# A change to a kernel

A Trainium2 kernel in Tile for eight cores. Each change is traced through the code before it is run; then its result is given, and at the end why.

## The inputs

From the reference program:

~~~python
kernel_name = 'mk_adaln_d1_jaxref_r8_75536b'
~~~

The reference program's inputs, by name, type and shape, before any split over the cores:

~~~text
L0_attn_hidden_states: bfloat16 [8, 256, 256]
L0_attn_wq: bfloat16 [256, 2048]
L0_attn_wk: bfloat16 [256, 512]
L0_attn_wv: bfloat16 [256, 512]
L0_attn_wo: bfloat16 [2048, 256]
L0_attn_query_scale: bfloat16 [128]
L0_attn_key_scale: bfloat16 [128]
L0_ffn_Wg: bfloat16 [8, 256, 256]
L0_ffn_Wu: bfloat16 [8, 256, 256]
L0_ffn_Wd: bfloat16 [8, 256, 256]
L0_ffn_Ga: bfloat16 [2, 256, 64]
L0_ffn_Gb: bfloat16 [2, 64, 256]
L0_ffn_Ua: bfloat16 [2, 256, 64]
L0_ffn_Ub: bfloat16 [2, 64, 256]
L0_ffn_Da: bfloat16 [2, 256, 64]
L0_ffn_Db: bfloat16 [2, 64, 256]
L0_ffn_Wr: bfloat16 [256, 8]
L0_ffn_temperature: bfloat16 [1]
L0_c: bfloat16 [8, 256]
L0_wmod: bfloat16 [256, 1536]
~~~

## The kernel

This version passes the check below.

~~~python
import math
import ml_dtypes
import numpy as np
import concourse.bass as bass
from concourse import mybir
from concourse.libnrt import PhysicalAddress, get_dma_mask_from_physical, logical_to_physical_core_id
BF = mybir.dt.bfloat16
FH = mybir.dt.float16
F32 = mybir.dt.float32
U32 = mybir.dt.uint32
A = mybir.AluOpType
AF = mybir.ActivationFunctionType
AX = mybir.AxisListType
ORDER = """
bn1 silu0 bn0 expw ba1 ba0 csh rsa csl csb_ mp.a rsb mr.a m1.a idb x32_ xh1 xh0 pT1 qkg_ pT0 hT1 hT0 A.k xl_ A.q01 raw.k cnt_ pwv_ sq.k m2.k A.q00
wvT_ raw.q01 red.k px_ sqa.q01 m1.q01 pow.k A.q11 m1.k m2.q01 ad.q01 raw.q11 M.0 pow.q01 eps.k rn.k sqa.q11 m1.q11 m2.q11 ad.q11 eps.q01 rn.q01 hb1
raw.q00 pow.q11 ad.k rp.ga sq.q00 m1.q00 A.q10 qn.k eps.q11 re.ga rn.q11 Me.0 rs.ga Av raw.q10 rt.ga ru.ga red.q00 M.1 sqa.q10 qn.q11 m2.q10 m1.q10
pow.q00 C.k ad.q10 Me.1 ev C.q11 m2.q00 T.k pow.q10 eps.q00 rn.q00 ad.q00 T.q11 pw.1 hb2 eps.q10 w16.1 S.12 rn.q10 wrf_ S.13 th.12 qn.q10 U.1 ex.12
mp.b pw.0 mr.b base.1 th.13 pm.12 C.q10 m1.b U.0 w16.0 T.q10 ex.13 mk.12 S.11 qn.q01 pv1.12 pm.13 th.11 S.10 rc1.12 dv1.12 pv0.12 ex.11 mk.13 rc0.12
C.q01 dv0.12 qn.q00 th.10 T.q01 pa.12 pm.11 S.03 ex.10 pv0.13 mk.11 aT.12 S.02 pm.10 base.0 th.03 pv0.11 rc0.13 dv0.13 wo.12 rc0.11 ex.03 pv1.11
dv0.11 mk.10 rc1.11 C.q00 dv1.11 th.02 pm.03 pv0.10 ex.02 T.q00 mk.03 rc0.10 pa.11 dv0.10 S.00 aT.11 pm.02 pv1.10 th.00 wo.11 mk.02 rc1.10 dv1.10
pv0.03 ex.00 pa.10 rc0.03 dv0.03 S.01 aT.10 pm.00 pv1.03 th.01 wo.10 rc1.03 mk.00 dv1.03 pv1.02 ex.01 pa.03 rc1.02 dv1.02 aT.03 pm.01 pv0.00 silu_warm
pv1.00 rc0.00 mk.01 dv0.00 wo.03 rc1.00 pv1.13 dv1.00 rc1.13 pv0.02 dv1.13 rc0.02 pv1.01 dv0.02 rc1.01 pa.02 dv1.01 aT.02 pa.13 wo.02 aT.13 pa.00
pv0.01 aT.00 wo.13 rc0.01 dv0.01 wo.00 x1a.1 pa.01 x1b.1 rp.gb aT.01 bn.1 re.gb wo.01 ba.1 rs.1 rs.gb x1a.0 xn.1 x1b.0 tp.1 bn.0 ba.0 h2f.1 rs.0 rt.gb
pl.1 h2.1 ru.gb tl.1 gu2.1 u.1 xn.0 inh.1 ua.1 ub.1 z1.1 rup.1 fb.1 tp.0 f2.1 mx.1 si2.1 ix.1 ixf.1 la.1 ma.1 mb.1 gu1.1 h2f.0 l1.1 mu2.1 h2.0 mc.1
la.0 fs.1 z2.1 si1.1 fz.1 gu0.1 w0.1 ws.1 l1.0 no.1 fd.1 fm.1 w1.1 mu1.1 pl.0 fr.1 gu0.0 tl.0 wt.1 u.0 inh.0 si0.1 z1.0 z2.0 ua.0 ub.0 mu0.1 rup.0
pb0.1 si0.0 fb.0 gu1.0 mx.0 fs.0 ix.0 wb0.1 f2.0 mu0.0 pb1.1 we0.1 si1.0 gu2.0 we1.1 wb1.1 ixf.0 mb.0 fz.0 w0.0 we2.1 dn0.1 si2.0 ws.0 no.0 ld.1 fd.0
fm.0 dn2.1 fr.0 dl.1 ma.0 mc.0 db.1 w1.0 dn1.1 wt.0 mu1.0 pb1.0 pb0.0 mu2.0 wb1.0 gu3.1 wb0.0 we2.0 we0.0 gu3.0 si3.1 we1.0 mu3.1 ld.0 si3.0 dn0.0
we3.1 dl.0 mu3.0 dn3.1 dn1.0 we3.0 y1.1 dn2.0 y2.1 db.0 dn3.0 send.1 y1.0 y2.0 send.0
"""
def input_shard_spec():
    return {
        "L0_attn_hidden_states": (("core_a", "core_b", "hbm"), None, None),
        "L0_c": (("core_a", "core_b", "hbm"), None),
    }
def _tables():
    S, D, W = 256, 128, 128
    half = D // 2
    inv = 1.0 / 10000.0 ** (np.arange(half, dtype=np.float32) / half)
    ang = np.outer(np.arange(S, dtype=np.float32), inv)
    cos = np.concatenate([np.cos(ang), np.cos(ang)], -1)
    sin = np.concatenate([np.sin(ang), -np.sin(ang)], -1)
    tok = lambda t: t.reshape(2, 128, D).transpose(1, 0, 2).reshape(128, 2 * D)
    pos = np.arange(S)
    win = (np.abs(pos[:, None] - pos[None, :]) <= W).astype(np.float32)
    cnt = win.sum(-1)
    winp = win.reshape(2, 128, S).transpose(1, 0, 2).reshape(128, 2 * S)
    h = np.concatenate([tok(cos), tok(sin), np.eye(128, dtype=np.float32), winp], 1).astype(np.float16)
    f = np.concatenate(
        [
            np.broadcast_to(1.0 / cnt, (128, S)),
            (1.0 / cnt).reshape(2, 128).T,
            cnt.reshape(2, 128).T,
            np.broadcast_to(np.arange(8), (128, 8)),
            np.eye(128),
        ],
        1,
    ).astype(np.float32)
    return h, f
def kernel(tc, ins, outs):
    nc = tc.nc
    v, s, g_, pe, sp = nc.vector, nc.scalar, nc.gpsimd, nc.tensor, nc.sync
    out = outs[0]
    tab_h, tab_f = _tables()
    d_h = nc.inline_tensor(tab_h, name="tab_h")
    d_f = nc.inline_tensor(tab_f, name="tab_f")
    i = {k[3:]: a for k, a in ins.items()}
    import contextlib
    es = contextlib.ExitStack()
    with es:
        wp = es.enter_context(tc.sbuf_pool(name="w", bufs=1))
        cp = es.enter_context(tc.sbuf_pool(name="c", bufs=1))
        rp = es.enter_context(tc.sbuf_pool(name="r", bufs=2))
        ps = es.enter_context(tc.psum_pool(name="ps", bufs=1))
        def big(name):
            return ps.tile([128, 1024], F32, name=name, tag="big", bufs=2)
        def mid(name, dt=F32):
            return ps.tile([128, 512 if dt == F32 else 1024], dt, name=name, tag="mid", bufs=2)
        warm = wp.tile([128, 1], F32, name="warm")
        v.memset(warm[:], 0.0)
        c_sb = wp.tile([128, 2], BF, name="c_sb")
        wk = wp.tile([128, 2, 512], BF, name="wk")
        tf = wp.tile([128, 396], F32, name="tf")
        qks = wp.tile([128, 2], BF, name="qks")
        x_sb = wp.tile([128, 2, 256], BF, name="x_sb")
        wmod_v = i["wmod"].rearrange("(p k) n -> p k n", k=2)
        wmod = wp.tile([128, 2, 1536], BF, name="wmod")
        th = wp.tile([128, 1152], FH, name="th")
        with tc.manual_schedule():
            s.dma_start(out=c_sb[:], in_=i["c"][0].rearrange("(p k) -> p k", k=2))
            s.dma_start(out=wk[:], in_=i["attn_wk"].rearrange("(k p) n -> p k n", p=128))
            s.activation(warm[:], warm[:], AF.Silu)
            sp.dma_start(out=x_sb[:], in_=i["attn_hidden_states"][0].rearrange("(t p) e -> p t e", p=128))
            sp.dma_start(out=wmod[:, :, 0:512], in_=wmod_v[:, :, 0:512])
            sp.dma_start(out=th[:, 0:640], in_=d_h[:, 0:640])
            sp.dma_start(out=qks[:, 0:1], in_=i["attn_query_scale"].rearrange("(p o) -> p o", o=1))
            sp.dma_start(out=qks[:, 1:2], in_=i["attn_key_scale"].rearrange("(p o) -> p o", o=1))
        wq = wp.tile([128, 2, 2048], BF, name="wq")
        wq_v = i["attn_wq"].rearrange("(k p) n -> p k n", p=128)
        wv = wp.tile([128, 2, 512], BF, name="wv")
        sp.dma_start(out=wq[:, :, 0:1024], in_=wq_v[:, :, 0:1024])
        sp.dma_start(out=wv[:], in_=i["attn_wv"].rearrange("(k p) n -> p k n", p=128))
        sp.dma_start(out=th[:, 640:1152], in_=d_h[:, 640:1152])
        sp.dma_start(out=tf[:], in_=d_f[:, :])
        sp.dma_start(out=wq[:, :, 1024:2048], in_=wq_v[:, :, 1024:2048])
        wo = wp.tile([128, 16, 256], BF, name="wo")
        sp.dma_start(out=wo[:], in_=i["attn_wo"].rearrange("(h p) n -> p h n", p=128))
        sp.dma_start(out=wmod[:, :, 512:1536], in_=wmod_v[:, :, 512:1536])
        wr = wp.tile([128, 2, 8], BF, name="wr")
        sp.dma_start(out=wr[:], in_=i["ffn_Wr"].rearrange("(k p) e -> p k e", p=128))
        temp = wp.tile([128, 1], BF, name="temp")
        sp.dma_start(out=temp[:], in_=i["ffn_temperature"].rearrange("(o p) -> o p", o=1).to_broadcast([128, 1]))
        wg = wp.tile([128, 8, 2, 256], BF, name="wg")
        wu = wp.tile([128, 8, 2, 256], BF, name="wu")
        wd = wp.tile([128, 8, 2, 256], BF, name="wd")
        gu_a = wp.tile([128, 2, 2, 128], BF, name="gu_a")
        gu_b = wp.tile([128, 2, 256], BF, name="gu_b")
        d_a = wp.tile([128, 2, 2, 64], BF, name="d_a")
        d_b = wp.tile([128, 256], BF, name="d_b")
        ev = lambda n: i[n].rearrange("e (k p) f -> p e k f", p=128)
        for lo, hi in ((0, 4), (4, 8)):
            for w_t, nm in ((wg, "ffn_Wg"), (wu, "ffn_Wu"), (wd, "ffn_Wd")):
                sp.dma_start(out=w_t[:, lo:hi], in_=ev(nm)[:, lo:hi])
        for e in range(2):
            sp.dma_start(out=gu_a[:, e, :, 0:64], in_=ev("ffn_Ga")[:, e])
            sp.dma_start(out=gu_a[:, e, :, 64:128], in_=ev("ffn_Ua")[:, e])
        sp.dma_start(out=gu_b[0:64], in_=i["ffn_Gb"].rearrange("e r f -> r e f"))
        sp.dma_start(out=gu_b[64:128], in_=i["ffn_Ub"].rearrange("e r f -> r e f"))
        for e in range(2):
            sp.dma_start(out=d_a[:, e], in_=ev("ffn_Da")[:, e])
        sp.dma_start(out=d_b[:], in_=i["ffn_Db"].rearrange("e r d -> (e r) d"))
        cos_t = th[:, 0:256].rearrange("p (t d) -> p t d", t=2)
        sin_t = th[:, 256:512].rearrange("p (t d) -> p t d", t=2)
        idh = th[:, 512:640]
        win = th[:, 640:1152].rearrange("p (k q) -> p k q", k=2)
        r0_row = tf[:, 0:256]
        r0_col = tf[:, 256:258]
        cnt_col = tf[:, 258:260]
        iota8 = tf[:, 260:268]
        idf = tf[:, 268:396]
        idb = wp.tile([128, 128], BF, name="idb")
        half_c = wp.tile([128, 8], F32, name="half_c")
        v.memset(half_c[:], 0.5)
        nhalf_c = wp.tile([128, 2], F32, name="nhalf_c")
        v.memset(nhalf_c[:], -0.5)
        u_bias = wp.tile([128, 1], F32, name="u_bias")
        v.memset(u_bias[:], (0.5 - 1.0 / math.e) / 0.6)
        T = {}
        def task(f):
            T[f.__name__] = f
            return f
        def reg(name, f):
            T[name] = f
        cs = cp.tile([128, 2], F32, name="cs")
        cs_hl = cp.tile([128, 2, 2], BF, name="cs_hl")
        reg("silu0", lambda: s.activation(cs[:], c_sb[:], AF.Silu))
        reg("expw", lambda: s.activation(warm[:], warm[:], AF.Exp))
        reg("csh", lambda: v.tensor_copy(cs_hl[:, :, 0], cs[:]))
        reg("csl", lambda: v.tensor_tensor(cs_hl[:, :, 1], cs[:], cs_hl[:, :, 0], op=A.subtract))
        reg("idb", lambda: v.tensor_copy(idb[:], idh))
        def mod_cols(cols, name):
            n = len(cols)
            pm = mid("pm_" + name)
            for j, c0 in enumerate(cols):
                for k in range(2):
                    pe.matmul(pm[:, 2 * j : 2 * j + 2], wmod[:, k, c0 : c0 + 128], cs_hl[:, k, :], start=(k == 0), stop=(k == 1), skip_group_check=True)
            return pm
        def mod_cols2(pm, m):
            n = m.shape[1]
            v.tensor_reduce(m[:], pm[:, 0 : 2 * n].rearrange("p (n h) -> p n h", h=2), axis=AX.X, op=A.add)
        mA = cp.tile([128, 4], F32, name="mA")
        mB = cp.tile([128, 4], F32, name="mB")
        pm_ = {}
        def mod_tasks(n, m, cols):
            def p():
                pm_[n] = mod_cols(cols, n)
            reg("mp." + n, p)
            reg("mr." + n, lambda: mod_cols2(pm_[n], m))
            reg("m1." + n, lambda: v.tensor_scalar(m[:, 2:4], m[:, 2:4], 1.0, None, op0=A.add))
        mod_tasks("a", mA, [0, 128, 256, 384])
        mod_tasks("b", mB, [768, 896, 1024, 1152])
        mv1 = cp.tile([128, 2, 2], F32, name="mv1")
        st1 = cp.tile([128, 2, 6], F32, name="st1")
        rs1 = cp.tile([128, 2], F32, name="rs1")
        xh = cp.tile([128, 2, 256], FH, name="xh")
        hT = cp.tile([128, 2, 256], FH, name="hT")
        pT_ = {}
        for t in range(2):
            reg("bn%d" % t, lambda t=t: v.bn_stats(st1[:, t], x_sb[:, t]))
            reg("ba%d" % t, lambda t=t: v.bn_aggr(mv1[:, t], st1[:, t]))
            reg("xh%d" % t, lambda t=t: v.tensor_scalar(xh[:, t], x_sb[:, t], mv1[:, t, 0:1], rs1[:, t : t + 1], op0=A.subtract, op1=A.mult))
        reg("rsa", lambda: g_.tensor_scalar(rs1[:], mv1[:, :, 1], 1e-5, None, op0=A.add))
        reg("rsb", lambda: g_.tensor_tensor(rs1[:], rs1[:], nhalf_c[:, 0:2], op=A.pow))
        def pT(k):
            pT_[k] = mid("pTx", FH)
            for t in range(2):
                pe.transpose(pT_[k][:, t * 128 : t * 128 + 128], xh[:, t, k * 128 : k * 128 + 128], idh)
        reg("pT0", lambda: pT(0))
        reg("pT1", lambda: pT(1))
        reg("hT0", lambda: s.activation(hT[:, 0], pT_[0][:, 0:256], AF.Identity, bias=mA[:, 0:1], scale=mA[:, 2:3]))
        reg("hT1", lambda: v.tensor_scalar(hT[:, 1], pT_[1][:, 0:256], mA[:, 3:4], mA[:, 1:2], op0=A.mult, op1=A.add))
        x32 = cp.tile([128, 2, 256], F32, name="x32")
        xl = cp.tile([128, 2, 256], FH, name="xl")
        @task
        def x32_():
            for t in range(2):
                g_.tensor_scalar(x32[:, t], x_sb[:, t], mv1[:, t, 0:1], rs1[:, t : t + 1], op0=A.subtract, op1=A.mult)
        @task
        def xl_():
            g_.tensor_tensor(xl[:], x32[:], xh[:], op=A.subtract)
        qk_g = cp.tile([128, 1], F32, name="qk_g")
        cs_b = cp.tile([128, 4, 128], BF, name="cs_b")
        @task
        def qkg_():
            v.tensor_tensor(qk_g[:], qks[:, 0:1], qks[:, 1:2], op=A.mult)
        @task
        def csb_():
            v.tensor_copy(cs_b[:], cs_hl[:].rearrange("p k h -> p (k h)")[:, :, None].to_broadcast([128, 4, 128]))
        b_, raw_, sq_, m1_, m2_, ss_, nr_, rn_, qn_, pq_, T_ = ({} for _ in range(11))
        def chunk(c):
            cos8 = cos_t[:, :, None, :].to_broadcast([128, 2, 4, 128]) if c == "k" else cos_t[:, int(c[1])][:, None, :].to_broadcast([128, 8, 128])
            sin8 = sin_t[:, :, None, :].to_broadcast([128, 2, 4, 128]) if c == "k" else sin_t[:, int(c[1])][:, None, :].to_broadcast([128, 8, 128])
            shp = (lambda a: a[:].rearrange("p (t h) d -> p t h d", t=2)) if c == "k" else (lambda a: a[:])
            def A_():
                b = big("b_" + c)
                for n in range(2):
                    t = n if c == "k" else int(c[1])
                    w_ap = wk if c == "k" else wq[:, :, (2 * int(c[2]) + n) * 512 : (2 * int(c[2]) + n) * 512 + 512]
                    for k in range(2):
                        pe.matmul(b[:, n * 512 : n * 512 + 512], hT[:, k, t * 128 : t * 128 + 128], w_ap[:, k], start=(k == 0), stop=(k == 1))
                b_[c] = b
            def raw():
                raw_[c] = rp.tile([128, 8, 128], FH, name="raw", bufs=3)
                s.activation(raw_[c][:].rearrange("p h d -> p (h d)"), b_[c][:], AF.Copy)
            def sq():
                sq_[c] = rp.tile([128, 8, 128], F32, name="sq", bufs=3)
                s.activation(sq_[c][:], raw_[c][:], AF.Square)
            def sqa():
                j_ = rp.tile([128, 8, 128], BF, name="sqj", bufs=2)
                ss_[c] = rp.tile([128, 8], F32, name="ss", bufs=3)
                for h in range(8):
                    s.activation(j_[:, h], raw_[c][:, h], AF.Square, accum_out=ss_[c][:, h : h + 1])
            def m1():
                m1_[c] = rp.tile([128, 8, 128], FH, name="m1", bufs=3)
                v.tensor_tensor(shp(m1_[c]), shp(raw_[c]), cos8, op=A.mult)
            def m2():
                m2_[c] = rp.tile([128, 8, 128], FH, name="m2", bufs=3)
                v.tensor_tensor(shp(m2_[c]), shp(raw_[c]), sin8, op=A.mult)
            def ad():
                f1, f2 = m1_[c], m2_[c]
                v.tensor_tensor(f1[:, :, 0:64], f1[:, :, 0:64], f2[:, :, 64:128], op=A.add)
                v.tensor_tensor(f1[:, :, 64:128], f1[:, :, 64:128], f2[:, :, 0:64], op=A.add)
            def red():
                ss_[c] = rp.tile([128, 8], F32, name="ss", bufs=3)
                v.tensor_reduce(ss_[c][:], sq_[c][:], axis=AX.X, op=A.add)
            def pow_():
                nr_[c] = rp.tile([128, 8], F32, name="nr", bufs=3)
                g_.tensor_tensor(nr_[c][:], ss_[c][:], half_c[:], op=A.pow)
            def eps():
                v.tensor_scalar(nr_[c][:], nr_[c][:], 1e-6, None, op0=A.add)
            def rn():
                rn_[c] = rp.tile([128, 8], F32, name="rn", bufs=3)
                v.reciprocal(rn_[c][:], nr_[c][:])
            def qn():
                qn_[c] = rp.tile([128, 8, 128], FH, name="qn", bufs=3)
                g_.tensor_tensor(qn_[c][:], m1_[c][:], rn_[c][:][:, :, None].to_broadcast([128, 8, 128]), op=A.mult)
            def qnv():
                qn_[c] = rp.tile([128, 8, 128], FH, name="qn", bufs=3)
                for h in range(8):
                    v.tensor_scalar(qn_[c][:, h], m1_[c][:, h], rn_[c][:, h : h + 1], None, op0=A.mult)
            def C_():
                pq_[c] = mid("pq_" + c, FH)
                for h in range(8):
                    pe.transpose(pq_[c][:, h * 128 : h * 128 + 128], qn_[c][:, h, :], idh)
            def T__():
                T_[c] = cp.tile([128, 8, 128], FH, name="T_" + c)
                of = T_[c][:].rearrange("p h q -> p (h q)")
                if c == "k":
                    s.activation(of, pq_[c][:], AF.Copy, scale=qk_g[:])
                else:
                    v.tensor_copy(of, pq_[c][:])
            def Ta():
                T_[c] = cp.tile([128, 8, 128], FH, name="T_" + c)
                s.activation(T_[c][:].rearrange("p h q -> p (h q)"), pq_[c][:], AF.Copy)
            for nm, f in (("A", A_), ("raw", raw), ("sq", sq), ("sqa", sqa), ("m1", m1), ("m2", m2), ("ad", ad), ("red", red), ("pow", pow_), ("eps", eps), ("rn", rn), ("qn", qn), ("qnv", qnv), ("C", C_), ("T", T__), ("Ta", Ta)):
                reg(nm + "." + c, f)
        for c in ("k", "q00", "q01", "q10", "q11"):
            chunk(c)
        v1 = cp.tile([128, 2, 4, 130], FH, name="v1")
        w16 = cp.tile([128, 2, 4, 130], FH, name="w16")
        base = cp.tile([128, 2, 4, 128], F32, name="base")
        pw_ = {}
        @task
        def cnt_():
            g_.memset(v1[:, :, :, 128:129], 1.0)
            for t in range(2):
                g_.tensor_copy(w16[:, t, :, 128:129], cnt_col[:, t : t + 1][:, :, None].to_broadcast([128, 4, 1]))
        @task
        def Av():
            b = big("b_v")
            for t in range(2):
                for k in range(2):
                    pe.matmul(b[:, t * 512 : t * 512 + 512], hT[:, k, t * 128 : t * 128 + 128], wv[:, k], start=(k == 0), stop=(k == 1))
            b_["v"] = b
        @task
        def ev():
            s.activation(v1[:, :, :, 0:128], b_["v"][:].rearrange("p (t h d) -> p t h d", t=2, h=4), AF.Copy)
        def win_sum(t):
            def pw():
                pw_[t] = mid("pw%d" % t)
                for k in range(2):
                    pe.matmul(pw_[t][:], win[:, k, t * 128 : t * 128 + 128], v1[:, k, :, 0:128], start=(k == 0), stop=(k == 1))
            def w16f():
                s.activation(w16[:, t, :, 0:128], pw_[t][:].rearrange("p (h d) -> p h d", h=4), AF.Copy)
            def basef():
                g_.tensor_scalar(base[:, t], w16[:, t, :, 0:128], r0_col[:, t : t + 1], None, op0=A.mult)
            reg("pw.%d" % t, pw)
            reg("w16.%d" % t, w16f)
            reg("base.%d" % t, basef)
        win_sum(0)
        win_sum(1)
        hb = cp.tile([128, 2, 256], F32, name="hb")
        wvT = cp.tile([128, 4, 256], BF, name="wvT")
        M32 = cp.tile([128, 2, 256], F32, name="M32")
        pu_ = {}
        @task
        def px_():
            px = pu_["px"] = mid("px")
            for e in range(2):
                n = 0
                for src in (xh, xl):
                    for k in range(2):
                        pe.matmul(px[:, e * 256 : e * 256 + 256], src[:, k, e * 128 : e * 128 + 128], win[:, k, :], start=(n == 0), stop=(n == 3))
                        n += 1
        @task
        def hb1():
            v.tensor_tensor(hb[:], pu_["px"][:].rearrange("p (e q) -> p e q", e=2), r0_row[:, None, :].to_broadcast([128, 2, 256]), op=A.mult)
        @task
        def hb2():
            for e in range(2):
                g_.tensor_scalar(hb[:, e], hb[:, e], mA[:, 2 + e : 3 + e], mA[:, e : e + 1], op0=A.mult, op1=A.add)
        @task
        def pwv_():
            p = pu_["pwv"] = mid("pwv", BF)
            for k in range(2):
                for h in range(4):
                    pe.transpose(p[:, h * 256 + k * 128 : h * 256 + k * 128 + 128], wv[:, k, h * 128 : h * 128 + 128], idb[:])
        @task
        def wvT_():
            v.tensor_copy(wvT[:].rearrange("p h e -> p (h e)"), pu_["pwv"][:])
        def m_half(e):
            def M():
                pu_[e] = mid("pM")
                for h in range(16):
                    pe.matmul(pu_[e][:, 0:256], wvT[:, h // 4, e * 128 : e * 128 + 128], wo[:, h, :], start=(h == 0), stop=(h == 15))
            def Me():
                s.activation(M32[:, e], pu_[e][:, 0:256], AF.Copy)
            reg("M.%d" % e, M)
            reg("Me.%d" % e, Me)
        m_half(0)
        m_half(1)
        row = {}
        def mod_row(c0, name):
            def p():
                pm = pu_[name] = mid("pr_" + name)
                for k in range(2):
                    for h in range(2):
                        pe.matmul(pm[:, 0:256], cs_b[:, 2 * k + h, :], wmod[:, k, c0 : c0 + 256], start=(k == 0 and h == 0), stop=(k == 1 and h == 1))
            r = row[name] = cp.tile([128, 256], F32, name="row_" + name)
            sg = cp.tile([128, 256], F32, name="sg_" + name)
            ab = cp.tile([128, 256], F32, name="ab_" + name)
            reg("rp." + name, p)
            reg("re." + name, lambda: s.activation(ab[:], pu_[name][:, 0:256], AF.Abs))
            reg("rs." + name, lambda: v.tensor_scalar(sg[:], pu_[name][:, 0:256], 0.0, 2.0, op0=A.is_ge, op1=A.mult))
            reg("rt." + name, lambda: v.tensor_scalar(sg[:], sg[:], -1.0, None, op0=A.add))
            reg("ru." + name, lambda: v.scalar_tensor_tensor(r[:], ab[:], 0.25, sg[:], op0=A.max, op1=A.mult))
        mod_row(512, "ga")
        mod_row(1280, "gb")
        rt = cp.tile([128, 1], F32, name="rt")
        wrf = cp.tile([128, 2, 8], F32, name="wrf")
        @task
        def wrf_():
            v.reciprocal(rt[:], temp[:])
            v.tensor_scalar(wrf[:], wr[:], rt[:], None, op0=A.mult)
        acc_, S_, t_, e_, p_, pv_, rsm_, dev_, pa_, aT_ = ({} for _ in range(10))
        def tok_tile(t):
            def U():
                acc_[t] = ps.tile([128, 512], F32, name="acc%d" % t, tag="acc", bufs=2)
                for e in range(2):
                    pe.matmul(acc_[t][:, 0:256], hb[:, e, t * 128 : t * 128 + 128], M32[:, e, :], start=(e == 0), stop=False, skip_group_check=True)
            reg("U.%d" % t, U)
        def unit(t, g):
            u = "%d%d" % (t, g)
            nq = "q%d%d" % (t, g // 2)
            def S():
                S_[u] = big("S")
                for k in range(2):
                    pe.matmul(S_[u][:, k * 512 : k * 512 + 512], T_["k"][:, k * 4 + g, :], T_[nq][:, (g % 2) * 4 : (g % 2) * 4 + 4, :], start=True, stop=True)
            def th_():
                t_[u] = rp.tile([128, 1024], F32, name="t32", bufs=2)
                s.activation(t_[u][:], S_[u][:], AF.Tanh, scale=1.0 / (50.0 * math.sqrt(128.0)))
            def ex():
                e_[u] = rp.tile([128, 1024], F32, name="e32", bufs=2)
                s.activation(e_[u][:], t_[u][:], AF.Exp, scale=50.0)
            def pm():
                p_[u] = rp.tile([128, 2, 4, 128], FH, name="p16", bufs=3)
                v.tensor_scalar(p_[u][:].rearrange("p k h q -> p (k h q)"), e_[u][:], -1.0, None, op0=A.add)
            def mk():
                k = 1 - t
                a = p_[u][:, k]
                g_.affine_select(a, a, pattern=[[0, 4], [-1 if t else 1, 128]], compare_op=A.is_ge, fill=0.0, base=0, channel_multiplier=1 if t else -1)
            def pv(x):
                p = pv_[u, x] = mid("pv")
                pvv = p[:, 0:258].rearrange("p (h d) -> p h d", h=2)
                pe.matmul(pvv, idh, w16[:, t, g, 0:129][:, None, :].to_broadcast([128, 2, 129]), start=True, stop=False, skip_group_check=True)
                for k in (t, 1 - t):
                    for h in range(2):
                        pe.matmul(pvv[:, h, :], p_[u][:, k, 2 * x + h, :], v1[:, k, g, 0:129], start=False, stop=(k == 1 - t), skip_group_check=True)
            def rc(x):
                rsm_[u, x] = rp.tile([128, 2], F32, name="rsm", bufs=4)
                v.reciprocal(rsm_[u, x][:], pv_[u, x][:, 0:258].rearrange("p (h d) -> p h d", h=2)[:, :, 128])
            def dv(x):
                if u not in dev_:
                    dev_[u] = rp.tile([128, 4, 128], FH, name="dev", bufs=3)
                pvv = pv_[u, x][:, 0:258].rearrange("p (h d) -> p h d", h=2)
                for h in range(2):
                    v.scalar_tensor_tensor(dev_[u][:, 2 * x + h, :], pvv[:, h, 0:128], rsm_[u, x][:, h : h + 1], base[:, t, g, :], op0=A.mult, op1=A.subtract)
            def pa():
                pa_[u] = mid("pa", FH)
                for h in range(4):
                    pe.transpose(pa_[u][:, h * 128 : h * 128 + 128], dev_[u][:, h, :], idh)
            def aT():
                aT_[u] = rp.tile([128, 4, 128], FH, name="aT", bufs=3)
                s.activation(aT_[u][:].rearrange("p h q -> p (h q)"), pa_[u][:, 0:512], AF.Copy)
            def aTv():
                aT_[u] = rp.tile([128, 4, 128], FH, name="aT", bufs=3)
                v.tensor_copy(aT_[u][:].rearrange("p h q -> p (h q)"), pa_[u][:, 0:512])
            def wo_():
                for h in range(4):
                    pe.matmul(acc_[t][:, 0:256], aT_[u][:, h, :], wo[:, g * 4 + h, :], start=False, stop=(g == 3 and h == 3), skip_group_check=True)
            for nm, f in (("S", S), ("th", th_), ("ex", ex), ("pm", pm), ("mk", mk), ("pa", pa), ("aT", aT), ("aTv", aTv), ("wo", wo_)):
                reg(nm + "." + u, f)
            for x in range(2):
                reg("pv%d.%s" % (x, u), lambda x=x: pv(x))
                reg("rc%d.%s" % (x, u), lambda x=x: rc(x))
                reg("dv%d.%s" % (x, u), lambda x=x: dv(x))
        for t in range(2):
            tok_tile(t)
            for g in range(4):
                unit(t, g)
        LOW, CEN = 0.5 - math.log(4.0 / 3.0), 1.0 / math.e
        def tail(t):
            sm = lambda n, w=8, dt=F32: cp.tile([128, w], dt, name="%s_%d" % (n, t))
            x1 = sm("x1", 256)
            st, mv, rs = sm("st", 6), sm("mv", 2), sm("rs", 1)
            xn = sm("xn", 256)
            h2 = cp.tile([128, 2, 128], BF, name="h2_%d" % t)
            h2f = cp.tile([128, 2, 128], F32, name="h2f_%d" % t)
            D = {}
            R = lambda n, f: reg("%s.%d" % (n, t), f)
            cols = lambda k: (mB[:, k : k + 1], mB[:, 2 + k : 3 + k])
            R("x1a", lambda: v.tensor_tensor(x1[:], acc_[t][:, 0:256], row["ga"][:], op=A.mult))
            R("x1b", lambda: v.tensor_tensor(x1[:], x1[:], x_sb[:, t], op=A.add))
            R("bn", lambda: v.bn_stats(st[:], x1[:]))
            R("ba", lambda: v.bn_aggr(mv[:], st[:]))
            def rs_():
                g_.tensor_scalar(rs[:], mv[:, 1:2], 1e-5, None, op0=A.add)
                g_.tensor_tensor(rs[:], rs[:], nhalf_c[:, 0:1], op=A.pow)
            R("rs", rs_)
            R("xn", lambda: v.tensor_scalar(xn[:], x1[:], mv[:, 0:1], rs[:], op0=A.subtract, op1=A.mult))
            def tp():
                D["p"] = mid("pT2")
                for k in range(2):
                    pe.transpose(D["p"][:, k * 128 : k * 128 + 128], xn[:, k * 128 : k * 128 + 128], idf)
            R("tp", tp)
            def h2f_():
                for k in range(2):
                    b, sc = cols(k)
                    v.tensor_scalar(h2f[:, k], D["p"][:, k * 128 : k * 128 + 128], sc, b, op0=A.mult, op1=A.add)
            R("h2f", h2f_)
            R("h2", lambda: s.activation(h2[:], h2f[:], AF.Copy))
            def pl():
                D["l"] = mid("pl")
                for k in range(2):
                    pe.matmul(D["l"][:, 0:8], h2f[:, k], wrf[:, k, :], start=(k == 0), stop=(k == 1))
            R("pl", pl)
            tl, u, inh, z, ua, rup, fb, mx, fz, f2, w0, ixf, ma, mb = (sm(n) for n in ("tl", "u", "inh", "z", "ua", "rup", "fb", "mx", "fz", "f2", "w0", "ixf", "ma", "mb"))
            ix = sm("ix", 8, U32)
            ws, no, fs = sm("ws", 1), sm("no", 1), sm("fs", 1)
            wtb = sm("wtb", 8, BF)
            R("tl", lambda: s.activation(tl[:], D["l"][:, 0:8], AF.Tanh, scale=0.5))
            R("u", lambda: s.activation(u[:], tl[:], AF.Tanh, scale=0.5 / 0.6, bias=u_bias[:]))
            R("inh", lambda: v.tensor_scalar(inh[:], tl[:], 0.5, 0.5, op0=A.mult, op1=A.add))
            R("z1", lambda: v.tensor_scalar(z[:], inh[:], LOW, None, op0=A.is_ge))
            R("z2", lambda: v.scalar_tensor_tensor(z[:], inh[:], 0.5, z[:], op0=A.is_le, op1=A.mult))
            R("ua", lambda: v.scalar_tensor_tensor(ua[:], u[:], -1.0, u[:], op0=A.mult, op1=A.max))
            R("ub", lambda: v.tensor_scalar(ua[:], ua[:], 1.0, None, op0=A.add))
            R("rup", lambda: v.reciprocal(rup[:], ua[:]))
            R("fb", lambda: v.tensor_scalar(fb[:], rup[:], 2.0, -1.0, op0=A.mult, op1=A.add))
            R("mx", lambda: v.max(mx[:], fb[:]))
            R("fz", lambda: v.tensor_tensor(fz[:], fb[:], z[:], op=A.mult))
            R("f2", lambda: v.tensor_tensor(f2[:], fb[:], fb[:], op=A.mult))
            R("ix", lambda: v.max_index(ix[:], mx[:], fb[:]))
            R("w0", lambda: v.tensor_tensor(w0[:], f2[:], fz[:], op=A.mult))
            R("ixf", lambda: v.tensor_copy(ixf[:, 0:2], ix[:, 0:2]))
            R("ws", lambda: v.tensor_reduce(ws[:], w0[:], axis=AX.X, op=A.add))
            R("ma", lambda: v.scalar_tensor_tensor(ma[:], iota8, ixf[:, 0:1], fb[:], op0=A.is_equal, op1=A.mult))
            R("mb", lambda: v.scalar_tensor_tensor(mb[:], iota8, ixf[:, 1:2], fb[:], op0=A.is_equal, op1=A.mult))
            R("no", lambda: v.tensor_scalar(no[:], ws[:], 1e-8, None, op0=A.is_lt))
            R("fs", lambda: v.tensor_tensor(fs[:], mx[:, 0:1], mx[:, 1:2], op=A.add))
            R("mc", lambda: v.tensor_tensor(ma[:], ma[:], mb[:], op=A.add))
            R("fd", lambda: v.scalar_tensor_tensor(fs[:], fs[:], no[:], ws[:], op0=A.mult, op1=A.add))
            R("w1", lambda: v.scalar_tensor_tensor(w0[:], ma[:], no[:], w0[:], op0=A.mult, op1=A.add))
            R("fm", lambda: v.tensor_scalar(fs[:], fs[:], 1e-8, None, op0=A.max))
            R("fr", lambda: v.reciprocal(fs[:], fs[:]))
            R("wt", lambda: v.tensor_scalar(wtb[:], w0[:], fs[:], None, op0=A.mult))
            wb = cp.tile([128, 8, 128], BF, name="wb_%d" % t)
            def pb(q):
                D["b", q] = mid("pb")
                for e in range(4):
                    n = q * 4 + e
                    pe.matmul(D["b", q][:, e * 128 : e * 128 + 128], wtb[:, n : n + 1].to_broadcast([128, 128]), idb[:], start=(e == 0), stop=True, skip_group_check=True)
            for q in range(2):
                R("pb%d" % q, lambda q=q: pb(q))
                R("wb%d" % q, lambda q=q: s.activation(wb[:, q * 4 : q * 4 + 4, :].rearrange("p e q -> p (e q)"), D["b", q][:], AF.Copy))
            l1 = [cp.tile([128, 128], BF, name="l1_%d%d" % (t, e)) for e in range(2)]
            dl = cp.tile([128, 128], BF, name="dl_%d" % t)
            sg_, m_ = {}, {}
            def la():
                D["la"] = mid("pl1")
                for e in range(2):
                    for k in range(2):
                        pe.matmul(D["la"][:, e * 128 : e * 128 + 128], gu_a[:, e, k, :], h2[:, k, :], start=(k == 0), stop=(k == 1))
            R("la", la)
            def l1f():
                for e in range(2):
                    s.activation(l1[e][:], D["la"][:, e * 128 : e * 128 + 128], AF.Copy)
            R("l1", l1f)
            def gu(p):
                b = D["gu", p] = big("ffn")
                for half, wt_, lr in ((0, wg, slice(0, 64)), (1, wu, slice(64, 128))):
                    for n in range(2):
                        e = 2 * p + n
                        for ft in range(2):
                            c0 = half * 512 + n * 256 + ft * 128
                            fs_ = slice(ft * 128, ft * 128 + 128)
                            for k in range(2):
                                pe.matmul(b[:, c0 : c0 + 128], wt_[:, e, k, fs_], h2[:, k, :], start=(k == 0), stop=(k == 1 and p > 0))
                            if p == 0:
                                pe.matmul(b[:, c0 : c0 + 128], gu_b[lr, e, fs_], l1[e][lr, :], start=False, stop=True)
            def si(p):
                sg_[p] = rp.tile([128, 512], BF, name="sgate", bufs=3)
                s.activation(sg_[p][:], D["gu", p][:, 0:512], AF.Silu)
            def mu(p):
                m_[p] = cp.tile([128, 2, 2, 128], BF, name="mid_%d%d" % (t, p))
                v.tensor_tensor(m_[p][:].rearrange("p e f q -> p (e f q)"), D["gu", p][:, 512:1024], sg_[p][:], op=A.mult)
            def we(p):
                v.tensor_tensor(m_[p][:], m_[p][:], wb[:, 2 * p : 2 * p + 2, :][:, :, None, :].to_broadcast([128, 2, 2, 128]), op=A.mult)
            def dn(p):
                if p == 0:
                    D["acc"] = ps.tile([128, 512], F32, name="accF%d" % t, tag="acc", bufs=2)
                for n in range(2):
                    for ft in range(2):
                        pe.matmul(D["acc"][:, 0:256], m_[p][:, n, ft, :], wd[:, 2 * p + n, ft, :], start=(p == 0 and n == 0 and ft == 0), stop=(p == 3 and n == 1 and ft == 1), skip_group_check=True)
            for p in range(4):
                R("gu%d" % p, lambda p=p: gu(p))
                R("si%d" % p, lambda p=p: si(p))
                R("mu%d" % p, lambda p=p: mu(p))
                R("we%d" % p, lambda p=p: we(p))
                R("dn%d" % p, lambda p=p: dn(p))
            def ld():
                D["ld"] = mid("pl2")
                for e in range(2):
                    rows = slice(64 * e, 64 * e + 64)
                    for ft in range(2):
                        pe.matmul(D["ld"][rows, 0:128], d_a[:, e, ft, :], m_[0][:, e, ft, :], start=(ft == 0), stop=(ft == 1), skip_group_check=True)
            R("ld", ld)
            R("dl", lambda: s.activation(dl[:], D["ld"][:, 0:128], AF.Copy))
            R("db", lambda: pe.matmul(D["acc"][:, 0:256], dl[:], d_b[:], start=False, stop=False, skip_group_check=True))
            y = sm("y", 256)
            R("y1", lambda: v.tensor_tensor(y[:], D["acc"][:, 0:256], row["gb"][:], op=A.mult))
            R("y2", lambda: v.tensor_tensor(yo[:, t], y[:], x1[:], op=A.add))
        yo = cp.tile([128, 2, 256], BF, name="yo")
        tail(0)
        tail(1)
        reg("silu_warm", lambda: s.activation(warm[:], warm[:], AF.Silu))
        got = [cp.tile([128, 7, 256], BF, name="got%d" % t) for t in range(2)]
        out_v = out.rearrange("r (t p) e -> t p r e", p=128)
        def send(cc, t):
            for arm in tc.SwitchCoreId([mybir.EngineType.Pool, mybir.EngineType.SP]):
                first = arm.logical - arm.logical % 8
                phys = [logical_to_physical_core_id(first + r, arm.node_id_4) for r in range(8)]
                rank = arm.logical % 8
                if rank == 0:
                    if t == 0:
                        cc.wait_entry_barrier(synchronizes=[got[0][:], got[1][:]])
                    sp.dma_start(out=out_v[t, :, 0], in_=yo[:, t])
                    n = sum(get_dma_mask_from_physical(phys[r], phys[0]).bit_count() for r in range(1, 8))
                    cc.wait_inc(cc.sems[t], n, acquire=[got[t][:]])
                    sp.dma_start(out=out_v[t, :, 1:8], in_=got[t][:])
                else:
                    to = PhysicalAddress.from_phys(phys[0], node_id=arm.node_id_4)
                    cc.remote_dma(
                        got[t][:, rank - 1],
                        yo[:, t],
                        remote_sem=cc.sems[t],
                        pid=to.pnc,
                        routing_id=to.rid,
                        dma_engine_mask=get_dma_mask_from_physical(phys[rank], phys[0]),
                    )
        with tc.collective(replica_groups=[list(range(8))], shared_outs=[got[0][:], got[1][:]], sems=2) as cc:
            reg("send.0", lambda: send(cc, 0))
            reg("send.1", lambda: send(cc, 1))
            with tc.manual_schedule():
                for n in ORDER.split():
                    T[n]()
~~~

## The check

Each version is built for the chip and then run in the instruction-level simulator with its race detector on. The run must end, and the outputs must be finite and agree with the reference within bounds. A version can fail by a data race, a semaphore race, a deadlock, NaN or inf, wrong values, a read of memory that it has not written, or a refusal by the build. The simulator fills memory that was never written with NaN and refuses most reads of bytes that still belong to an earlier tile. Tile gives a tile its slot at its first write; tiles of one tag take their slots in the order in which the code first writes them, while other ready work may be reordered; a deadlock over slots is found when the kernel is built.

## Change 1, to the kernel above

~~~diff
--- before.py
+++ after.py
@@ -12,21 +12,21 @@
 AF = mybir.ActivationFunctionType
 AX = mybir.AxisListType
 ORDER = """
-bn1 silu0 bn0 expw ba1 ba0 csh rsa csl csb_ mp.a rsb mr.a m1.a idb x32_ xh1 xh0 pT1 qkg_ pT0 hT1 hT0 A.k xl_ A.q01 raw.k cnt_ pwv_ sq.k m2.k A.q00
-wvT_ raw.q01 red.k px_ sqa.q01 m1.q01 pow.k A.q11 m1.k m2.q01 ad.q01 raw.q11 M.0 pow.q01 eps.k rn.k sqa.q11 m1.q11 m2.q11 ad.q11 eps.q01 rn.q01 hb1
-raw.q00 pow.q11 ad.k rp.ga sq.q00 m1.q00 A.q10 qn.k eps.q11 re.ga rn.q11 Me.0 rs.ga Av raw.q10 rt.ga ru.ga red.q00 M.1 sqa.q10 qn.q11 m2.q10 m1.q10
-pow.q00 C.k ad.q10 Me.1 ev C.q11 m2.q00 T.k pow.q10 eps.q00 rn.q00 ad.q00 T.q11 pw.1 hb2 eps.q10 w16.1 S.12 rn.q10 wrf_ S.13 th.12 qn.q10 U.1 ex.12
-mp.b pw.0 mr.b base.1 th.13 pm.12 C.q10 m1.b U.0 w16.0 T.q10 ex.13 mk.12 S.11 qn.q01 pv1.12 pm.13 th.11 S.10 rc1.12 dv1.12 pv0.12 ex.11 mk.13 rc0.12
-C.q01 dv0.12 qn.q00 th.10 T.q01 pa.12 pm.11 S.03 ex.10 pv0.13 mk.11 aT.12 S.02 pm.10 base.0 th.03 pv0.11 rc0.13 dv0.13 wo.12 rc0.11 ex.03 pv1.11
-dv0.11 mk.10 rc1.11 C.q00 dv1.11 th.02 pm.03 pv0.10 ex.02 T.q00 mk.03 rc0.10 pa.11 dv0.10 S.00 aT.11 pm.02 pv1.10 th.00 wo.11 mk.02 rc1.10 dv1.10
-pv0.03 ex.00 pa.10 rc0.03 dv0.03 S.01 aT.10 pm.00 pv1.03 th.01 wo.10 rc1.03 mk.00 dv1.03 pv1.02 ex.01 pa.03 rc1.02 dv1.02 aT.03 pm.01 pv0.00 silu_warm
-pv1.00 rc0.00 mk.01 dv0.00 wo.03 rc1.00 pv1.13 dv1.00 rc1.13 pv0.02 dv1.13 rc0.02 pv1.01 dv0.02 rc1.01 pa.02 dv1.01 aT.02 pa.13 wo.02 aT.13 pa.00
-pv0.01 aT.00 wo.13 rc0.01 dv0.01 wo.00 x1a.1 pa.01 x1b.1 rp.gb aT.01 bn.1 re.gb wo.01 ba.1 rs.1 rs.gb x1a.0 xn.1 x1b.0 tp.1 bn.0 ba.0 h2f.1 rs.0 rt.gb
-pl.1 h2.1 ru.gb tl.1 gu2.1 u.1 xn.0 inh.1 ua.1 ub.1 z1.1 rup.1 fb.1 tp.0 f2.1 mx.1 si2.1 ix.1 ixf.1 la.1 ma.1 mb.1 gu1.1 h2f.0 l1.1 mu2.1 h2.0 mc.1
-la.0 fs.1 z2.1 si1.1 fz.1 gu0.1 w0.1 ws.1 l1.0 no.1 fd.1 fm.1 w1.1 mu1.1 pl.0 fr.1 gu0.0 tl.0 wt.1 u.0 inh.0 si0.1 z1.0 z2.0 ua.0 ub.0 mu0.1 rup.0
-pb0.1 si0.0 fb.0 gu1.0 mx.0 fs.0 ix.0 wb0.1 f2.0 mu0.0 pb1.1 we0.1 si1.0 gu2.0 we1.1 wb1.1 ixf.0 mb.0 fz.0 w0.0 we2.1 dn0.1 si2.0 ws.0 no.0 ld.1 fd.0
-fm.0 dn2.1 fr.0 dl.1 ma.0 mc.0 db.1 w1.0 dn1.1 wt.0 mu1.0 pb1.0 pb0.0 mu2.0 wb1.0 gu3.1 wb0.0 we2.0 we0.0 gu3.0 si3.1 we1.0 mu3.1 ld.0 si3.0 dn0.0
-we3.1 dl.0 mu3.0 dn3.1 dn1.0 we3.0 y1.1 dn2.0 y2.1 db.0 dn3.0 send.1 y1.0 y2.0 send.0
+pe_warm bn1 bn0 silu0 ba0 ba1 expw csh rsa csl csb_ rsb pe_wfree mp.a idb mr.a x32_ xh0 xh1 qkg_ m1.a pT0 pT1 hT0 hT1 A.k xl_ raw.k sq.k m2.k A.q01
+m1.k red.k A.q00 raw.q01 cnt_ ad.k pow.k px_ raw.q00 m1.q01 m2.q01 sq.q01 A.q10 hb1 sq.q00 red.q01 Av hb2 raw.q10 red.q00 pwv_ pow.q01 ev A.q11 eps.k
+rn.k wvT_ sqa.q10 pow.q00 pw.1 eps.q01 rn.q01 ad.q01 M.0 m2.q00 qn.q01 eps.q00 rn.q00 w16.1 m1.q00 raw.q11 qnv.k pw.0 Me.0 pow.q10 m1.q11 w16.0 C.q01
+sqa.q11 m2.q11 M.1 T.q01 base.0 eps.q10 rn.q10 ad.q11 ad.q00 pow.q11 C.k Me.1 m1.q10 rp.ga T.k wrf_ U.1 m2.q10 qn.q00 re.ga eps.q11 rn.q11 rs.ga S.02
+ad.q10 S.03 th.02 rt.ga mp.b qn.q11 ru.ga C.q00 mr.b th.03 m1.b rp.gb T.q00 U.0 re.gb ex.03 rs.gb qn.q10 S.01 rt.gb ru.gb ex.02 C.q11 pm.03 S.00 T.q11
+th.01 mk.03 C.q10 pm.02 base.1 th.00 pv1.03 T.q10 S.13 rc1.03 ex.00 dv1.03 pv0.03 mk.02 S.10 rc0.03 dv0.03 th.13 pv0.02 pm.00 pv1.02 ex.01 rc0.02 S.11
+mk.00 dv0.02 rc1.02 th.11 dv1.02 pv1.00 rc1.00 pa.02 dv1.00 ex.11 aTv.02 pv0.00 pm.01 ex.13 pa.03 wo.02 rc0.00 mk.01 dv0.00 th.10 aTv.03 pa.00 pm.11
+pv0.01 aT.00 pm.13 S.12 mk.11 ex.10 pv1.01 rc0.01 mk.13 dv0.01 wo.00 th.12 rc1.01 pm.10 pv1.13 dv1.01 wo.03 mk.10 ex.12 rc1.13 pa.01 dv1.13 aT.01
+pm.12 pv0.10 silu_warm pv0.11 rc0.10 mk.12 dv0.10 wo.01 rc0.11 pv1.11 dv0.11 rc1.11 pv1.10 dv1.11 rc1.10 pv0.13 dv1.10 rc0.13 pa.10 dv0.13 aT.10 x1a.0
+pa.13 x1b.0 pv1.12 aT.13 bn.0 wo.10 rc1.12 ba.0 dv1.12 pv0.12 rs.0 pa.11 rc0.12 dv0.12 wo.13 aT.11 xn.0 pa.12 tp.0 aT.12 wo.11 h2f.0 wo.12 h2.0 pl.0
+x1a.1 la.0 tl.0 gu1.0 u.0 inh.0 l1.0 z1.0 z2.0 x1b.1 bn.1 gu0.0 si1.0 ba.1 ua.0 rs.1 ub.0 rup.0 mu1.0 xn.1 gu2.0 fb.0 si0.0 mx.0 fz.0 f2.0 fs.0 ix.0
+w0.0 mu0.0 tp.1 si2.0 ws.0 gu3.0 no.0 h2f.1 fd.0 mu2.0 h2.1 pl.1 fm.0 si3.0 fr.0 ixf.0 gu2.1 mb.0 ma.0 tl.1 u.1 mc.0 mu3.0 la.1 w1.0 si2.1 inh.1 gu3.1
+wt.0 ua.1 z1.1 l1.1 z2.1 mu2.1 pb0.0 ub.1 si3.1 rup.1 gu0.1 fb.1 f2.1 wb0.0 mx.1 fz.1 fs.1 ix.1 ixf.1 ma.1 mb.1 we0.0 mc.1 we1.0 pb1.0 si0.1 ld.0 w0.1
+ws.1 dn0.0 wb1.0 no.1 w1.1 fd.1 dl.0 dn1.0 fm.1 we3.0 fr.1 db.0 wt.1 dn3.0 we2.0 mu0.1 pb0.1 dn2.0 mu3.1 wb0.1 pb1.1 we0.1 gu1.1 wb1.1 y1.0 y2.0 we3.1
+dn0.1 send.0 si1.1 we2.1 ld.1 mu1.1 dn2.1 dl.1 db.1 we1.1 dn3.1 dn1.1 y1.1 y2.1 send.1
 """
 def input_shard_spec():
     return {
@@ -78,6 +78,8 @@
             return ps.tile([128, 512 if dt == F32 else 1024], dt, name=name, tag="mid", bufs=2)
         warm = wp.tile([128, 1], F32, name="warm")
         v.memset(warm[:], 0.0)
+        idle = wp.tile([128, 512], BF, name="idle")
+        v.memset(idle[:], 0.0)
         c_sb = wp.tile([128, 2], BF, name="c_sb")
         wk = wp.tile([128, 2, 512], BF, name="wk")
         tf = wp.tile([128, 396], F32, name="tf")
@@ -114,7 +116,8 @@
         wu = wp.tile([128, 8, 2, 256], BF, name="wu")
         wd = wp.tile([128, 8, 2, 256], BF, name="wd")
         gu_a = wp.tile([128, 2, 2, 128], BF, name="gu_a")
-        gu_b = wp.tile([128, 2, 256], BF, name="gu_b")
+        gu_b = wp.tile([128, 2, 2, 256], BF, name="gu_b")
+        g_.memset(gu_b[:], 0.0)
         d_a = wp.tile([128, 2, 2, 64], BF, name="d_a")
         d_b = wp.tile([128, 256], BF, name="d_b")
         ev = lambda n: i[n].rearrange("e (k p) f -> p e k f", p=128)
@@ -124,8 +127,8 @@
         for e in range(2):
             sp.dma_start(out=gu_a[:, e, :, 0:64], in_=ev("ffn_Ga")[:, e])
             sp.dma_start(out=gu_a[:, e, :, 64:128], in_=ev("ffn_Ua")[:, e])
-        sp.dma_start(out=gu_b[0:64], in_=i["ffn_Gb"].rearrange("e r f -> r e f"))
-        sp.dma_start(out=gu_b[64:128], in_=i["ffn_Ub"].rearrange("e r f -> r e f"))
+        sp.dma_start(out=gu_b[0:64, 0], in_=i["ffn_Gb"].rearrange("e r f -> r e f"))
+        sp.dma_start(out=gu_b[64:128, 1], in_=i["ffn_Ub"].rearrange("e r f -> r e f"))
         for e in range(2):
             sp.dma_start(out=d_a[:, e], in_=ev("ffn_Da")[:, e])
         sp.dma_start(out=d_b[:], in_=i["ffn_Db"].rearrange("e r d -> (e r) d"))
@@ -151,6 +154,12 @@
             return f
         def reg(name, f):
             T[name] = f
+        def pe_warm(n):
+            b = big("b_warm")
+            for _ in range(n):
+                pe.matmul(b[:, 0:512], idle[:, 0:128], idle[:], start=True, stop=True)
+        reg("pe_wfree", lambda: None)
+        reg("pe_warm", lambda: pe_warm(9))
         cs = cp.tile([128, 2], F32, name="cs")
         cs_hl = cp.tile([128, 2, 2], BF, name="cs_hl")
         reg("silu0", lambda: s.activation(cs[:], c_sb[:], AF.Silu))
@@ -233,7 +242,7 @@
                 raw_[c] = rp.tile([128, 8, 128], FH, name="raw", bufs=3)
                 s.activation(raw_[c][:].rearrange("p h d -> p (h d)"), b_[c][:], AF.Copy)
             def sq():
-                sq_[c] = rp.tile([128, 8, 128], F32, name="sq", bufs=3)
+                sq_[c] = rp.tile([128, 8, 128], F32, name="sq", bufs=2)
                 s.activation(sq_[c][:], raw_[c][:], AF.Square)
             def sqa():
                 j_ = rp.tile([128, 8, 128], BF, name="sqj", bufs=2)
@@ -241,7 +250,7 @@
                 for h in range(8):
                     s.activation(j_[:, h], raw_[c][:, h], AF.Square, accum_out=ss_[c][:, h : h + 1])
             def m1():
-                m1_[c] = rp.tile([128, 8, 128], FH, name="m1", bufs=3)
+                m1_[c] = rp.tile([128, 8, 128], FH, name="m1", bufs=4)
                 v.tensor_tensor(shp(m1_[c]), shp(raw_[c]), cos8, op=A.mult)
             def m2():
                 m2_[c] = rp.tile([128, 8, 128], FH, name="m2", bufs=3)
@@ -259,7 +268,7 @@
             def eps():
                 v.tensor_scalar(nr_[c][:], nr_[c][:], 1e-6, None, op0=A.add)
             def rn():
-                rn_[c] = rp.tile([128, 8], F32, name="rn", bufs=3)
+                rn_[c] = rp.tile([128, 8], F32, name="rn", bufs=4)
                 v.reciprocal(rn_[c][:], nr_[c][:])
             def qn():
                 qn_[c] = rp.tile([128, 8, 128], FH, name="qn", bufs=3)
@@ -360,12 +369,12 @@
         m_half(0)
         m_half(1)
         row = {}
-        def mod_row(c0, name):
+        def mod_row(c0, name, parts):
             def p():
                 pm = pu_[name] = mid("pr_" + name)
                 for k in range(2):
-                    for h in range(2):
-                        pe.matmul(pm[:, 0:256], cs_b[:, 2 * k + h, :], wmod[:, k, c0 : c0 + 256], start=(k == 0 and h == 0), stop=(k == 1 and h == 1))
+                    for h in range(parts):
+                        pe.matmul(pm[:, 0:256], cs_b[:, 2 * k + h, :], wmod[:, k, c0 : c0 + 256], start=(k == 0 and h == 0), stop=(k == 1 and h == parts - 1))
             r = row[name] = cp.tile([128, 256], F32, name="row_" + name)
             sg = cp.tile([128, 256], F32, name="sg_" + name)
             ab = cp.tile([128, 256], F32, name="ab_" + name)
@@ -374,8 +383,8 @@
             reg("rs." + name, lambda: v.tensor_scalar(sg[:], pu_[name][:, 0:256], 0.0, 2.0, op0=A.is_ge, op1=A.mult))
             reg("rt." + name, lambda: v.tensor_scalar(sg[:], sg[:], -1.0, None, op0=A.add))
             reg("ru." + name, lambda: v.scalar_tensor_tensor(r[:], ab[:], 0.25, sg[:], op0=A.max, op1=A.mult))
-        mod_row(512, "ga")
-        mod_row(1280, "gb")
+        mod_row(512, "ga", 2)
+        mod_row(1280, "gb", 1)
         rt = cp.tile([128, 1], F32, name="rt")
         wrf = cp.tile([128, 2, 8], F32, name="wrf")
         @task
@@ -397,13 +406,13 @@
                 for k in range(2):
                     pe.matmul(S_[u][:, k * 512 : k * 512 + 512], T_["k"][:, k * 4 + g, :], T_[nq][:, (g % 2) * 4 : (g % 2) * 4 + 4, :], start=True, stop=True)
             def th_():
-                t_[u] = rp.tile([128, 1024], F32, name="t32", bufs=2)
+                t_[u] = rp.tile([128, 1024], F32, name="t32", bufs=5)
                 s.activation(t_[u][:], S_[u][:], AF.Tanh, scale=1.0 / (50.0 * math.sqrt(128.0)))
             def ex():
-                e_[u] = rp.tile([128, 1024], F32, name="e32", bufs=2)
+                e_[u] = t_[u]
                 s.activation(e_[u][:], t_[u][:], AF.Exp, scale=50.0)
             def pm():
-                p_[u] = rp.tile([128, 2, 4, 128], FH, name="p16", bufs=3)
+                p_[u] = rp.tile([128, 2, 4, 128], FH, name="p16", bufs=5)
                 v.tensor_scalar(p_[u][:].rearrange("p k h q -> p (k h q)"), e_[u][:], -1.0, None, op0=A.add)
             def mk():
                 k = 1 - t
@@ -417,11 +426,11 @@
                     for h in range(2):
                         pe.matmul(pvv[:, h, :], p_[u][:, k, 2 * x + h, :], v1[:, k, g, 0:129], start=False, stop=(k == 1 - t), skip_group_check=True)
             def rc(x):
-                rsm_[u, x] = rp.tile([128, 2], F32, name="rsm", bufs=4)
+                rsm_[u, x] = rp.tile([128, 2], F32, name="rsm", bufs=2)
                 v.reciprocal(rsm_[u, x][:], pv_[u, x][:, 0:258].rearrange("p (h d) -> p h d", h=2)[:, :, 128])
             def dv(x):
                 if u not in dev_:
-                    dev_[u] = rp.tile([128, 4, 128], FH, name="dev", bufs=3)
+                    dev_[u] = rp.tile([128, 4, 128], FH, name="dev", bufs=4)
                 pvv = pv_[u, x][:, 0:258].rearrange("p (h d) -> p h d", h=2)
                 for h in range(2):
                     v.scalar_tensor_tensor(dev_[u][:, 2 * x + h, :], pvv[:, h, 0:128], rsm_[u, x][:, h : h + 1], base[:, t, g, :], op0=A.mult, op1=A.subtract)
@@ -476,9 +485,9 @@
             def h2f_():
                 for k in range(2):
                     b, sc = cols(k)
-                    v.tensor_scalar(h2f[:, k], D["p"][:, k * 128 : k * 128 + 128], sc, b, op0=A.mult, op1=A.add)
+                    s.activation(h2f[:, k], D["p"][:, k * 128 : k * 128 + 128], AF.Identity, bias=b, scale=sc)
             R("h2f", h2f_)
-            R("h2", lambda: s.activation(h2[:], h2f[:], AF.Copy))
+            R("h2", lambda: v.tensor_copy(h2[:], h2f[:]))
             def pl():
                 D["l"] = mid("pl")
                 for k in range(2):
@@ -538,7 +547,7 @@
             R("l1", l1f)
             def gu(p):
                 b = D["gu", p] = big("ffn")
-                for half, wt_, lr in ((0, wg, slice(0, 64)), (1, wu, slice(64, 128))):
+                for half, wt_ in ((0, wg), (1, wu)):
                     for n in range(2):
                         e = 2 * p + n
                         for ft in range(2):
@@ -547,7 +556,7 @@
                             for k in range(2):
                                 pe.matmul(b[:, c0 : c0 + 128], wt_[:, e, k, fs_], h2[:, k, :], start=(k == 0), stop=(k == 1 and p > 0))
                             if p == 0:
-                                pe.matmul(b[:, c0 : c0 + 128], gu_b[lr, e, fs_], l1[e][lr, :], start=False, stop=True)
+                                pe.matmul(b[:, c0 : c0 + 128], gu_b[:, half, e, fs_], l1[e][:], start=False, stop=True)
             def si(p):
                 sg_[p] = rp.tile([128, 512], BF, name="sgate", bufs=3)
                 s.activation(sg_[p][:], D["gu", p][:, 0:512], AF.Silu)
~~~

### Trace

1. The hunks, in order.
 - ORDER is replaced. New names are `pe_warm`, `pe_wfree`, `sq.q01`, `red.q01`, `qnv.k`, `aTv.02` and `aTv.03`; send.0 now precedes send.1.
 - `idle` [128,512] BF is added with a memset.
 - `gu_b` gets a half axis and a Pool memset, with its two DMAs retargeted.
 - `pe_warm` makes 9 matmuls into a "big" tile.
 - Slot counts: sq 3→2, m1 3→4, rn 3→4, t32 2→5, p16 3→5, rsm 4→2, dev 3→4. Tag e32 is gone, so exp runs in place.
 - `mod_row` takes `parts`; "gb" uses 1.
 - `h2f` moves to ScalarE and `h2` to VectorE.
 - In `gu`, the low-rank matmul uses K=128.

2. SBUF space, bytes per partition. Pool w: wk 2048, tf 1584, x_sb 1024, wmod 6144, th 2304, wq 8192, wv 2048, wo 8192, wg/wu/wd 24576, gu_a 1024, gu_b 2048, d_a+d_b 1024, idb 256, idle 1024, small 90: 61578.
 Pool c: xh, hT, x32, xl 5120; cs_b 1024; five T_ 10240; v1+w16 4160; base 4096; hb, wvT, M32 6144; six row tiles 6144; yo 1024; got 7168; small 192; two tails of 12032: 69376.
 Pool r: raw 6144, sq 8192, sqj 4096, m1 8192, m2 6144, qn 6144, t32 20480, p16 10240, dev 4096, aT 3072, sgate 3072, small 336: 80208.
 The sum is 211162. Rounding tiles up to 32 bytes adds about 742, giving 211904. The Trainium skill's SBUF page gives about 208 KiB usable, 212992. It fits by about 1 KiB, a thin margin.

3. PSUM: big 2×4 KiB, mid 2×2 KiB and acc 2×2 KiB make 16 KiB, unchanged. `pe_warm` uses tag big and its 512 fp32 columns fill one bank.

4. Does tag big (2 slots) deadlock? First writes: warm, A.k, A.q01, A.q00, A.q10, Av, A.q11, S.02, S.03, S.01, S.00, S.13, S.10, S.11, S.12, then gu1.0, gu0.0, gu2.0, gu3.0, gu2.1, gu3.1, gu0.1, gu1.1.
 A.q01 waits only for the warm matmuls. A.q00 needs `raw.k`, listed earlier. Av needs `raw.q00`, earlier. S.13 needs `th.01`, earlier. S.12 needs `th.10`: "th.10 aTv.03 pa.00 pm.11 / pv0.01 aT.00 pm.13 S.12". gu2.0 needs `si1.0 mu1.0`: "mu1.0 xn.1 gu2.0". gu1.1 needs `mu3.1`: "mu3.1 wb0.1 pb1.1 we0.1 gu1.1". Every release precedes its waiter.

5. Tag mid (2 slots), each allocation against the last readers two back.
 - pT1 needs mr.a; px needs hT0; pwv needs hT1; pw.1 needs hb1; M.0 needs wvT_; pw.0 needs w16.1; C.q01 needs Me.0. All precede.
 - M.1 needs w16.0, C.k needs T.q01, rp.ga needs Me.1, mp.b needs T.k, C.q00 needs re.ga/rs.ga, rp.gb needs mr.b, C.q11 needs T.q00, C.q10 needs re.gb/rs.gb, pv1.03 needs T.q11, pv0.03 needs T.q10. All precede.
 - Middle: pa.02 needs dv1.02 ("dv1.02 pv1.00 rc1.00 pa.02"); pv0.00 needs dv1.00; pa.00 needs dv0.00; pv1.13 needs dv0.01; pv0.10 needs dv1.13; pa.10 needs dv1.10 ("pv0.13 dv1.10 rc0.13 pa.10").
 - End: tp.0 needs aT.11, pl.0 needs aT.12, la.0 needs h2f.0, tp.1 needs tl.0, pl.1 needs l1.0, la.1 needs h2f.1, pb0.0 needs tl.1, pb1.0 needs l1.1, ld.0 needs wb0.0, pb0.1 needs wb1.0, pb1.1 needs dl.0, ld.1 needs wb0.1. No cycle.

6. Rotating SBUF tags.
 - sq=2: sq.q00 is third and needs `red.k`, listed before.
 - ss=3: sqa.q10 needs pow.k, sqa.q11 needs pow.q01.
 - m1=4: m1.q10 is fifth and needs `qnv.k`, earlier. rn=4: rn.q11 likewise.
 - m2=3: m2.q11 needs ad.k, m2.q10 needs ad.q01. raw=3: raw.q10 needs sq.k, m1.k, m2.k. qn=3: qn.q11 needs C.q01, qn.q10 needs C.k.
 - t32=5: th.11 is sixth and needs pm.03, earlier. p16=5: pm.13 needs pv*.03, pm.12 needs pv*.00.
 - rsm=2: each rc is followed by its dv before the next-but-one rc.
 - dev=4: dv1.13 is fifth and needs pa.02, earlier; dv1.12 needs pa.01.
 - aT=3: aT.01 needs wo.02, aT.12 needs wo.10. sgate=3: si1.1 needs mu2.1, earlier.
 All close.

7. Is anything read before it is written in the new order? `hT0` follows `m1.a`. S.02 and S.03 read T.q01, S.01 and S.00 read T.q00, S.13 and S.12 T.q11, S.10 and S.11 T.q10, all after T.k. `U.1` follows Me.1 and hb2. `gu0.0` follows `l1.0`. ws precedes w1 in both tails. we2 and we3 follow wb1. ld follows we0. dn0 opens each accF. x1a.1 comes after wo.12, the last wo of t=1. None found.

8. The `stop` flag: dn3.0 now precedes dn2.0, and dn3.1 precedes dn1.1, with `start=False` on the later ones. The Trainium skill's PSUM page says `last_mm` behaves as 0x0, so they still accumulate. These matmuls carry `skip_group_check=True`, so the group check is also bypassed.

9. `gu_b`: half 0 has Gb in rows 0–63 and zeros in 64–127; half 1 has zeros and then Ub. `gu_b[:, half, e, fs_]` times all of `l1[e]` therefore gives Gb·l1[0:64] or Ub·l1[64:128]. `g_.memset(gu_b[:], 0.0)` precedes both DMAs in the text, so Tile orders the overlap. Without it the zero rows would be NaN; it covers them.

10. In-place exp: `e_[u] = t_[u]` has identical input and output patterns, and pm is the last reader. The ScalarE h2f computes scale·in+bias from mB after `m1.b`, with a PSUM source and SBUF target, both legal. `aTv` reads PSUM on VectorE, also legal. `idle` is memset before `pe_warm`, so its unread product is finite.

11. `mod_row(1280, "gb", 1)` drops the low half of silu(c). Start is at k=0,h=0 and stop at k=1,h=0, so the group is well formed. The gate's magnitude changes by about 2^-9 relative. Can `is_ge` flip a sign? Only for a column whose value is within roughly a thousandth of typical size; a flip there changes gb by 0.5 over one column. That is possible over 8×256 columns, but rare, and the inputs and bounds are not printed. It remains a residual risk.

12. Sends: send.0 comes after y2.0 and now holds the entry barrier ahead of both waits. `sems[0]` and `sems[1]` stay separate, one per t. y2.1 writes `yo[:, 1]`, disjoint from the `yo[:, 0]` that send.0 reads. After send.0 the remaining work until send.1 is on PE, ScalarE and VectorE, which the Pool and SP arms do not hold. No cycle across cores.

13. Weighing: no certain fault. The riskiest new access is the full-K read of `gu_b`, closed by `g_.memset(gu_b[:], 0.0)`. The residual doubts are the 1 KiB SBUF margin and the bf16-only gate row. The forecast is a pass.

Verdict before the run: it passes the check (chance of passing: 80 in 100).

### Result

The version passed the check.

## Why change 1 passed

A near version deadlocked:

~~~text
concourse.bass_interp.DeadlockException: Deadlock detected!
Tile p16_834 (needed by I-835, InstTensorScalarPtr from kernel.py::416) is waiting for a slot of tag 'p16' (without tag= or offset=, a tile's tag is its name) of pool 'r' (bufs=3); all of that tag's slots are held by p16_767, p16_777, p16_805.
Tile pv_861 (needed by I-862, InstMatmult from kernel.py::424) is waiting for a slot of tag 'mid' of pool 'ps' (bufs=2); all of that tag's slots are held by pv_836, pv_843.
If the tiles on a line above must be live at the same time, raise bufs= for their tag or give some of them another tag.
[cut]
~~~

From that version to this one (the hunks that bear on the fault; 4 others are left out):

~~~diff
--- before.py
+++ after.py
@@ -407,11 +407,11 @@
                     pe.matmul(S_[u][:, k * 512 : k * 512 + 512], T_["k"][:, k * 4 + g, :], T_[nq][:, (g % 2) * 4 : (g % 2) * 4 + 4, :], start=True, stop=True)
             def th_():
-                t_[u] = rp.tile([128, 1024], F32, name="t32", bufs=2)
+                t_[u] = rp.tile([128, 1024], F32, name="t32", bufs=5)
                 s.activation(t_[u][:], S_[u][:], AF.Tanh, scale=1.0 / (50.0 * math.sqrt(128.0)))
             def ex():
-                e_[u] = rp.tile([128, 1024], F32, name="e32", bufs=2)
+                e_[u] = t_[u]
                 s.activation(e_[u][:], t_[u][:], AF.Exp, scale=50.0)
             def pm():
-                p_[u] = rp.tile([128, 2, 4, 128], FH, name="p16", bufs=3)
+                p_[u] = rp.tile([128, 2, 4, 128], FH, name="p16", bufs=5)
                 v.tensor_scalar(p_[u][:].rearrange("p k h q -> p (k h q)"), e_[u][:], -1.0, None, op0=A.add)
             def mk():
~~~

The near version broke at tag p16. The new ORDER first writes it in the order 03, 02, 00, 01, 11, 13, 10, 12. It lists `pm.12 pv0.10 silu_warm pv0.11` before pv1.11, the last reader of unit 11's tile, so four tiles (11, 13, 10, 12) must be live together. With `bufs=5`, `pm.12`, the eighth write, needs three earlier tiles released; those of units 03, 02 and 00 are, since their last readers (for unit 00, pv1.00 and pv0.00) come earlier; the same ORDER therefore builds.

The near version had `bufs=3`. Counting ids along ORDER makes p16_767, p16_777 and p16_805 the tiles of units 11, 13 and 10, and p16_834 that of `pm.12`. pv_836 and pv_843 are then pv0.10 and pv0.11, and pv_861 is pv1.11. `pm.12` waits for pv1.11. pv1.11 waits for a mid slot, which needs rc0.10 and dv0.10. Those follow `pm.12` on VectorE inside `manual_schedule()`. That closes the cycle.

The deciding rule, that a slot frees only after its tile's last access (for these p16 tiles their last reader), fits the message and the kernel's order. By count four slots would suffice (not run). The m1, rn, rsm and dev edits do not carry the repair: each count walks clean at its old value too (not run singly); so does sq's, but a third sq slot of 4096 bytes would not fit in SBUF beside t32=5 and p16=5.

On a chip. No chip run of this version is shown, and a pass in the simulator leaves that open.

The trace in hindsight. Step 6 decided it: "pm.12 needs pv*.00" is right for five slots, though the step did not show that three slots would deadlock. Step 2 is false in one figure: "two tails of 12032". Each tail has fourteen 32-byte fp32 `sm` tiles, from tl to mb, and totals 12064. Pool c is then 69440 and the sum 211226; with the 742 bytes of rounding it is 211968, which leaves about 850 bytes under about 212,800, so the conclusion stands. The pass settles the two doubts left open in step 13: the space fits, and the one-part gate row stays within this check's bounds on its inputs. Step 11 rested on unprinted inputs and bounds.

To carry over. When a new manual order delays a tile's last reader, count the tiles of that tag live at each first write, and check that the reader freeing the slot does not depend on work queued behind the waiting write.
